# A change to a kernel

A Trainium2 kernel in Tile. Each change is traced through the code before it is run; then its result is given, and at the end why.

## The inputs

From the reference program:

~~~python
kernel_name = 'mk_metaformer_d2_conv_nchw256_4e8ece'
~~~

The reference program's inputs, by name, type and shape:

~~~text
x: float32 [2, 256, 64, 64]
L0_conv_w_qk: float32 [512, 256]
L0_conv_qk_g: float32 [512]
L0_conv_qk_b: float32 [512]
L0_conv_qk_m: float32 [512]
L0_conv_qk_v: float32 [512]
L0_conv_w_v: float32 [256, 256]
L0_conv_v_g: float32 [256]
L0_conv_v_b: float32 [256]
L0_conv_v_m: float32 [256]
L0_conv_v_v: float32 [256]
L0_conv_w_pe: float32 [256, 1, 5, 5]
L0_conv_pe_g: float32 [256]
L0_conv_pe_b: float32 [256]
L0_conv_pe_m: float32 [256]
L0_conv_pe_v: float32 [256]
L0_conv_w_proj: float32 [256, 256]
L0_conv_pr_g: float32 [256]
L0_conv_pr_b: float32 [256]
L0_conv_pr_m: float32 [256]
L0_conv_pr_v: float32 [256]
L0_ffn_U_i: float32 [256, 256]
L0_ffn_V_i: float32 [256, 256]
L0_ffn_b_i: float32 [256]
L0_ffn_U_f: float32 [256, 256]
L0_ffn_V_f: float32 [256, 256]
L0_ffn_b_f: float32 [256]
L0_ffn_U_c: float32 [256, 256]
L0_ffn_V_c: float32 [256, 256]
L0_ffn_b_c: float32 [256]
L0_ffn_U_o: float32 [256, 256]
L0_ffn_V_o: float32 [256, 256]
L0_ffn_b_o: float32 [256]
L1_conv_w_hw: float32 [32, 1, 3, 3]
L1_conv_b_hw: float32 [32]
L1_conv_w_w: float32 [32, 1, 1, 11]
L1_conv_b_w: float32 [32]
L1_conv_w_h: float32 [32, 1, 11, 1]
L1_conv_b_h: float32 [32]
L1_conv_ln_g: float32 [32]
L1_conv_ln_b: float32 [32]
L1_conv_in_proj_w: float32 [128, 32]
L1_conv_conv1d_w: float32 [64, 1, 4]
L1_conv_conv1d_b: float32 [64]
L1_conv_x_proj_w: float32 [34, 64]
L1_conv_dt_proj_w: float32 [64, 2]
L1_conv_dt_proj_b: float32 [64]
L1_conv_A_log: float32 [64, 16]
L1_conv_D: float32 [64]
L1_conv_out_proj_w: float32 [32, 64]
L1_ffn_gate_w: float32 [256, 8]
L1_ffn_gate_b: float32 [8]
L1_ffn_W1: float32 [8, 256, 512]
L1_ffn_b1: float32 [8, 512]
L1_ffn_W2: float32 [8, 512, 256]
L1_ffn_b2: float32 [8, 256]
~~~

## The kernel

This version passes the check below. Parts that the changes do not touch are left out, as marked.

~~~python
from contextlib import ExitStack
import numpy as np
import concourse.bass as bass
import concourse.tile as tile
from concourse import mybir
from concourse.bass import ds
from concourse.masks import make_identity
F32 = mybir.dt.float32
BF16 = mybir.dt.bfloat16
I32 = mybir.dt.int32
AF = mybir.ActivationFunctionType
ALU = mybir.AluOpType
AX = mybir.AxisListType
PSUM = bass.MemoryType.PSUM
P = 128
B, C, HH, WW = 2, 256, 64, 64
N = HH * WW
HEADS, HD, AREA = 8, 32, 4
NA = N // AREA
AROWS = HH // AREA
# ... lines 21 to 24 left out
GC, DI, DS, DTR = 32, 64, 16, 2
ML = 1024
E, HID = 8, 512
TB, RB = 512, 256
# ... lines 29 to 37 left out
def window(d, size, lo=0, hi=None):
    hi = size if hi is None else hi
    return max(0, -(lo + d)), min(size, hi - lo - d)
class Shared:
    def __init__(self, tc, ctx, ap):
        nc = tc.nc
        cp = ctx.enter_context(tc.tile_pool(name="shared", bufs=1))
# ... lines 45 to 57 left out
        at = COL[name].start + i
        return self.prm[lo:hi, at : at + 1]
def bn_fold(nc, pool, eps, g, b, m, v, name):
# ... lines 61 to 63 left out
    nc.scalar.activation(s, v, AF.Sqrt, bias=eps)
# ... lines 65 to 67 left out
    nc.vector.tensor_tensor(t, b, t, ALU.subtract)
    return s, t
def area_attention(tc, sh, ap):
    nc, x = tc.nc, sh.x
    NM, NQ, GH = NA // P, NA // 512, HEADS // 2
    AREAS = [(b, a) for b in range(B) for a in range(AREA)]
    FULL, HALVES = slice(0, NA), [slice(512 * h, 512 * h + 512) for h in range(NQ)]
    with ExitStack() as ctx:
        cp = ctx.enter_context(tc.tile_pool(name="a_const", bufs=1))
        p1 = ctx.enter_context(tc.tile_pool(name="a_1", bufs=1))
        p2 = ctx.enter_context(tc.tile_pool(name="a_2", bufs=2))
        p3 = ctx.enter_context(tc.tile_pool(name="a_3", bufs=3))
        ps1 = ctx.enter_context(tc.tile_pool(name="a_psum_1", bufs=3, space=PSUM))
        ps2 = ctx.enter_context(tc.tile_pool(name="a_psum_2", bufs=1, space=PSUM))
        ctx.enter_context(tc.manual_schedule())
        for i, (b, a) in enumerate(AREAS):
            eng = nc.sync if i % 2 == 0 else nc.scalar
            cut = slice(a * NA, (a + 1) * NA)
            eng.dma_start(x[:, :, b, cut], ap["x"][b, :, cut].rearrange("(c p) n -> p c n", p=P))
        w = {}
        for name in ("wq", "wk", "wv", "wpr"):
            src = ap[name].rearrange("(c p) o -> p c o", p=P)
            w[name] = cp.tile(list(src.shape), F32, name=name)
            nc.gpsimd.dma_start(w[name], src)
        ones = cp.tile([P, HD], F32, name="ones")
        nc.gpsimd.memset(ones, 1.0)
        ones_b = cp.tile([P, P], BF16, name="ones_b")
# ... lines 95 to 105 stand in the diff
            latest[0] = op.ins
        def wide():
            return ps1.tile([P, 2, 512], F32, name="ps", tag="ps")
        def bank():
            return ps2.tile([P, 512], F32, name="po", tag="po")
        def temp(name, A):
            if (name, A) not in held:
                if early[0] is not None and A == 0:
                    held[name, A] = early[0].tile([P, NA], F32, name=name)
                else:
                    held[name, A] = p3.tile([P, NA], F32, name=name, tag="tmp")
            return held[name, A]
        def project(wt, c, src, half, out):
            for k in range(2):
                nc.tensor.matmul(
                    out, wt[:, k, c * P : (c + 1) * P], src(k)[:, HALVES[half]], start=k == 0, stop=k == 1
                )
        def area(A):
            b, a = AREAS[A]
            return x[:, :, b, a * NA : (a + 1) * NA]
        def average(src, to, half):
            ps = bank()
            for c in range(2):
                nc.tensor.matmul(ps, sh.mean_w, src[c][:, HALVES[half]], start=c == 0, stop=c == 1)
            nc.scalar.copy(to[:, HALVES[half]], ps)
        def mean(A, half):
            average([area(A)[:, c] for c in range(2)], temp("pm", A), half)
        def centre(A, c, at=FULL):
            if A not in xns:
                xns[A] = p1.tile([P, 2, NA], F32, name="xn")
            mark(nc.vector.tensor_tensor(xns[A][:, c, at], area(A)[:, c, at], temp("pm", A)[:, at], ALU.subtract))
        def square(A, c, at=FULL):
            nc.scalar.activation(temp(f"sq{c}", A)[:, at], xns[A][:, c, at], AF.Square)
        def variance(A, half):
            average([temp(f"sq{c}", A) for c in range(2)], temp("var", A), half)
        def root(A, part, at=FULL):
            n = (at.stop - at.start) // 32
            if part == 0:
                turned = temp("ln_t", A)[:, at]
                mark(nc.vector.transpose(turned, temp("var", A)[:, at]))
# ... lines 146 to 152 stand in the diff
                    temp("ln_r", A)[:, at].rearrange("p (k i) -> p k i", i=32),
                    y.unsqueeze(2).to_broadcast([P, n, 32]),
                ))
        def scale(A, c, at=FULL):
            mark(nc.vector.tensor_tensor(xns[A][:, c, at], xns[A][:, c, at], temp("ln_r", A)[:, at], ALU.mult))
        def columns(t):
            return lambda k: t[:, k]
        def v_half(A, c, half):
            if A not in vhs:
                vhs[A] = p2.tile([P, 2, AROWS + 4, WW], F32, name="vh")
            ps, r0 = bank(), 2 + half * AROWS // NQ
            project(w["wv"], c, columns(xns[A]), half, ps)
            nc.scalar.activation(
                vhs[A][:, c, r0 : r0 + AROWS // NQ].rearrange("p r w -> p (r w)"), ps, AF.Identity,
                scale=s_v[:, c : c + 1], bias=t_v[:, c : c + 1],
            )
            if half == 0 and AREAS[A][1] > 0:
                nc.gpsimd.tensor_copy(vhs[A][:, c, 0:2], vhs[A - 1][:, c, AROWS : AROWS + 2])
                nc.gpsimd.tensor_copy(vhs[A - 1][:, c, AROWS + 2 :], vhs[A][:, c, 2:4])
        def v_tokens(A, c, half):
            blocks = bank().rearrange("p (m d) -> p m d", d=P)
            src = vhs[A][:, c, 2 : 2 + AROWS].rearrange("p r w -> p (r w)")
            if half == 0:
                vts[A, c] = p2.tile([P, NM, P], F32, name="vt")
            for m in range(HM):
                at = (half * HM + m) * P
                nc.tensor.transpose(blocks[:, m], src[:, at : at + P], sh.ident)
            nc.scalar.copy(vts[A, c][:, half * HM : half * HM + HM], blocks)
        def rows_of(wt, G, half, name, s, t, ps):
            A, c = GROUPS[G]
            ps = bank() if ps is None else ps
            project(wt, c, columns(xns[A]), half, ps)
            out = p2.tile([P, 512], F32, name=f"{name}{half}")
            nc.scalar.activation(out, ps, AF.Identity, scale=s[:, c : c + 1], bias=t[:, c : c + 1])
# ... lines 187 to 221 stand in the diff
            nc.tensor.matmul(
                ps, held.pop("parts").rearrange("p h k i -> p (h k i)"), ident_b, start=True, stop=True
            )
            rows = p1.tile([n, P], BF16, name="rows")
            nc.scalar.copy(rows, ps)
            mxs[G, half] = p2.tile([P, 512], BF16, name=f"mx{half}")
            for h in range(GH):
                nc.sync.dma_start(
                    mxs[G, half][HD * h : HD * h + 3].rearrange("k (i n) -> k i n", n=P),
                    rows[3 * HM * h : 3 * HM * (h + 1)],
                )
        def taps(A):
            vh, a = vhs[A], AREAS[A][1]
            for lower in range(2):
                for c in range(2):
                    if not lower:
                        acc = accs[A, c] = p1.tile([P, AROWS, WW], F32, name=f"acc{c}")
                        nc.vector.tensor_scalar(
                            acc, vh[:, c, 2 : 2 + AROWS], w_pe[:, c, 12:13], t_pe[:, c : c + 1], ALU.mult, ALU.add
                        )
                        yield
                    for k in range(25):
                        dy, dx = k // 5 - 2, k % 5 - 2
                        if dy == 0 and dx == 0 or (dy > 0) != lower:
                            continue
                        r0, r1 = window(dy, AROWS, AROWS * a, HH)
                        w0, w1 = window(dx, WW)
                        part = accs[A, c][:, r0:r1, w0:w1]
                        mark(nc.vector.scalar_tensor_tensor(
                            part, vh[:, c, 2 + r0 + dy : 2 + r1 + dy, w0 + dx : w1 + dx],
                            w_pe[:, c, k : k + 1], part, ALU.mult, ALU.add,
                        ))
                        yield
        def add_taps(A, c):
# ... lines 256 to 271 stand in the diff
                at = slice(HD * h, HD * h + 3)
                nc.tensor.matmul(
                    tiles[h // 2][:, h % 2], ones_b[at], mxs[G, n][at],
                    start=True, stop=False, tile_position=(HD * h, 0),
                )
            for h in range(GH):
                nc.tensor.matmul(
                    tiles[h // 2][:, h % 2], k[head(h), m % HM * P : (m % HM + 1) * P], qs[G, n][head(h)],
                    start=False, stop=True, tile_position=(HD * h, 0),
                )
            exs = []
            for i in range(2):
                exs.append(pe.tile([P, 2, 512], F32, name=f"ex{i}{m % 2}", bufs=1 if m % 2 else 3))
                nc.scalar.activation(exs[i], tiles[i], AF.Exp, scale=HD**-0.5)
            return exs
        values_of = [None]
        def on_columns(to, h, lhs, exs, first, last):
            nc.tensor.matmul(
                to[head(h)], lhs, exs[h // 2][:, h % 2], start=first, stop=last, tile_position=(0, HD * h)
            )
        def values(G, n, m, exs):
            A, c = GROUPS[G]
            if m == 0:
                values_of[0] = ps2.tile([P, 512], F32, name="av_o")
            for h in range(GH):
                on_columns(values_of[0], h, vts[A, c][:, m, head(h)], exs, m == 0, m == NM - 1)
            if m == NM - 1:
                if n == 0:
                    ys[A, c] = p3.tile([P, NA], F32, name="y")
                nc.scalar.copy(ys[A, c][:, HALVES[n]], values_of[0])
        def sums(G, n, half, pairs):
            ps = bank()
            for i, exs in enumerate(pairs):
                for h in range(GH):
                    on_columns(ps, h, ones, exs, i == 0, i == len(pairs) - 1)
            if half == 0:
                held["sum"] = p1.tile([P, 512], F32, name="sum")
                nc.scalar.copy(held["sum"], ps)
# ... lines 310 to 316 stand in the diff
            nc.vector.transpose(
                total.rearrange("p (k i) -> p k i", i=32), small.unsqueeze(2).to_broadcast([P, 512 // 32, 32])
            )
            mark(nc.vector.tensor_tensor(y, y, total, ALU.mult))
        with ExitStack() as own:
            early[0] = own.enter_context(tc.tile_pool(name="a_early", bufs=1))
            def fold(name, k):
                cols = sh.prm[:, COL[name]].rearrange("p (f k) -> p f k", k=k)
                return bn_fold(nc, cp, sh.eps5, *(cols[:, f] for f in range(4)), name)
            s_qk, t_qk = fold("qk", 4)
            s_v, t_v = fold("v", 2)
            s_pe, t_pe = fold("pe", 2)
            s_pr, t_pr = fold("pr", 2)
            for half in range(2):
                mean(0, half)
            def norm(at, half):
# ... lines 333 to 336 left out
                variance(0, half)
                yield
                root(0, 0, at)
                yield
                root(0, 1, at)
                for c in range(2):
                    scale(0, c, at)
                yield
            first, second = (norm(at, half) for half, at in enumerate(HALVES))
# ... lines 346 to 350 left out
            for _ in first:
                pass
            query(0, 0, wide()[:, 0])
            key(0, 0, wide()[:, 0])
# ... lines 355 to 361 left out
            for _ in second:
                pass
            v_tokens(0, 0, 0)
            maxima(0, 3)
            key(0, 1, wide()[:, 0])
            nc.scalar.activation(p1.tile([P, 1], F32, name="idle"), sh.eps5, AF.Exp)
            v_half(0, 0, 1)
            maxima(0, 4)
            v_half(0, 1, 1)
            maxima(0, 5)
            query(1, 0)
            maxima(0, 6)
            key(1, 0)
            maxima(0, 7)
            join(0, 0, nc.vector)
            place(0, 0)
            v_tokens(0, 0, 1)
            query(0, 1)
            w_pe = cp.tile([P, 2, 25], F32, name="w_pe")
            for c in range(2):
                every = sh.prm[:, COL["w_pe"]].rearrange("p (c k) -> p c k", c=2)
# ... lines 383 to 395 stand in the diff
                2: [(1, v_half, 1, 0)], 3: [(1, v_half, 0, 1)], 4: [(1, v_half, 1, 1)],
                6: [(-1, output, 1, 1)], 7: [(1, v_tokens, 0, 0)], 8: [(1, v_tokens, 0, 1)],
                10: [(2, mean, 0)], 14: [(2, mean, 1)],
            },
        ]
        LATE_AROUND = [
# ... lines 402 to 416 stand in the diff
        }
        AHEAD = {t: [(1, t + 2)] if t < 14 else [(2, t - 14)] for t in range(16)}
        order = [(0, 8 + i) for i in range(8)] + [(1, i) for i in range(16)]
        AHEAD_FIRST = dict(AHEAD)
        for t in range(14):
            AHEAD_FIRST[t] = [order.pop(0) for _ in range(2 if t < 10 else 1)]
        TAPS = [
            [1, 0, 0, 2, 2, 2, 2, 1, 0, 0, 1, 2, 2, 2, 3, 2],
            [2, 0, 2, 2, 3, 2, 2, 1, 1, 0, 3, 2, 3, 2, 2, 1],
        ]
        TAPS_FIRST = [
            [0] * 10 + [1, 2, 3, 2, 3, 2],
            [2, 0, 2, 2, 3, 3, 3, 2, 2, 0, 3, 3, 3, 3, 3, 3],
        ]
        def works(G, t, *tables):
            A, c = GROUPS[G]
            mine, around = tables
            plan = [(f, G + k, a, len(GROUPS)) for k, f, *a in mine.get(t, ())]
            plan += [(f, A + k, a, len(AREAS)) for k, f, *a in around.get(t, ())]
            for f, at, a, end in plan:
                if 0 <= at < end:
                    f(at, *a)
        pending, due, pairs, odd = None, {}, [], None
        at_end = mybir.DependencyInfo(mybir.DependencyClass.Sync, mybir.DependencyReason.DATA)
        conv = iter(())
        for g in range(16 * len(GROUPS)):
            G, t = divmod(g, 16)
            A, c = GROUPS[G]
            n, m = divmod(t, NM)
            new = G == 0
            if t == 0 and c == 0:
                conv = taps(A)
            if g == 16 * len(GROUPS) - 3:
                for co in range(2):
                    to = area(A)[:, co]
                    nc.vector.tensor_scalar(to, to, t_pr[:, co : co + 1], None, ALU.add)
            exs = scores(G, n, m)
            if pending is not None:
                values(*pending)
            works(G, t, SMALL_FIRST if new else SMALL, {})
            mm, before = None, latest[0]
            for k, at in (AHEAD_FIRST if new else AHEAD).get(t, ()):
                if G + k < len(GROUPS):
                    mm = maxima(G + k, at)
            pair = None
            if m % 2:
                pair = (pairs[-1][0], exs[0])
# ... lines 464 to 471 stand in the diff
                next(conv, None)
            works(G, t, FIRST if new else MINE, AROUND[c])
            if g in due:
                sums(*due.pop(g))
            works(G, t, LATE_FIRST if new else LATE, LATE_AROUND_FIRST if new else LATE_AROUND[c])
            pending = G, n, m, exs
            if m % 2:
                odd = exs[1]
                if m % 4 == 3:
                    due[g + 2] = G, n, m // 4, pairs
                    pairs = pairs[-1:]
            else:
                pairs = (pairs if m % 4 else []) + [exs]
        nc.gpsimd.tensor_tensor(pairs[-1][1], pairs[-1][1], odd, ALU.add)
        values(*pending)
        last = len(AREAS) - 1
        acc = accs.pop((last, 1)).rearrange("p r w -> p (r w)")
        for half, at in enumerate(HALVES):
# ... lines 490 to 492 left out
            y = ys[last, 1][:, at]
            nc.vector.tensor_tensor(y, y, acc[:, at], ALU.add)
            outs = [wide()[:, 0] for _ in range(2)]
            for k in range(2):
                for co, ps in enumerate(outs):
                    nc.tensor.matmul(
                        ps, w["wpr"][:, k, co * P : (co + 1) * P], ys[last, k][:, at], start=k == 0, stop=k == 1
                    )
            for co, ps in enumerate(outs):
                to = area(last)[:, co, at]
                nc.vector.scalar_tensor_tensor(to, ps, s_pr[:, co : co + 1], to, ALU.mult, ALU.add)
def root_steps(nc, pool, v, shape, eps, name="ir"):
    a, f, t = (pool.tile(shape, F32, name=f"{name}_{n}") for n in "aft")
# ... lines 506 to 514 left out
    for _ in range(3):
# ... lines 516 to 520 left out
def three_parts(nc, pool, rest, name):
    shape = list(rest.shape)
    parts = pool.tile(shape, BF16, name=name)
    nc.vector.memset(parts, 0.0)
    part = pool.tile(shape, BF16, name=f"{name}_part")
    for i in range(3):
        nc.vector.tensor_copy(part, rest)
        nc.vector.tensor_copy(parts[32 * i : 32 * i + 1], part[32 * i : 32 * i + 1])
        if i < 2:
            nc.vector.tensor_tensor(rest, rest, part, ALU.subtract)
    return parts
def recurrence(tc, sh, ap, mx, chunks):
    nc, x, tok = tc.nc, sh.x, sh.tok
    xn, xrows = mx.xn, mx.xrows
    M, K = B * CH, 4
    AFTER, EARLY = STEPS - 16, 4
    with ExitStack() as ctx:
        cp = ctx.enter_context(tc.tile_pool(name="r_const", bufs=1))
# ... lines 539 to 542 left out
        bias = cp.tile([P, 2, 3], F32, name="bias")
        nc.gpsimd.tensor_copy(bias, sh.prm[:, COL["lb"]].rearrange("p (c g) -> p c g", g=3))
        nc.gpsimd.tensor_scalar(bias[:, :, 0:2], bias[:, :, 0:2], 0.5, None, ALU.mult)
# ... lines 546 to 555 left out
        def turn_step(to, j):
            for c in range(2):
                nc.tensor.transpose(to[:, c * P : c * P + P], by_step[:, c, j], sh.ident)
        def back_step(to, xt):
            for c in range(2):
                nc.tensor.transpose(to[:, c], xt[:, c], sh.ident)
        def normalise(tag, steps, again):
            with ExitStack() as own:
                wp = own.enter_context(tc.tile_pool(name=f"r_norm{tag}", bufs=3))
                pt = own.enter_context(tc.tile_pool(name=f"r_psum_t{tag}", bufs=2, space=PSUM))
                pb = own.enter_context(tc.tile_pool(name=f"r_psum_b{tag}", bufs=2, space=PSUM))
                own.enter_context(tc.manual_schedule())
                def turn(j):
# ... lines 569 to 572 left out
                    turned = pt.tile([P, K, C], F32, name="turned")
                    for k in range(K):
                        turn_step(turned[:, k], j + k)
                    nc.scalar.copy(xr, turned)
                    nc.sync.dma_start(by_rows[:, j : j + K], xr)
                    return xr
                def measure(xr):
# ... lines 580 to 586 left out
                    nc.scalar.activation(inv, mv[:, :, 1], AF.Sqrt, bias=sh.eps5)
                    return xr, mv, inv
                def scale(xr, mv, inv):
# ... lines 590 to 593 left out
                    for k in range(K):
                        xt = wp.tile([P, 2, P], F32, name="xt", bufs=4)
                        eng = nc.gpsimd if k == K - 1 else nc.vector
                        at = xr[:, k].rearrange("p (c m) -> p c m", c=2)
                        eng.tensor_scalar(xt, at, inv[:, k : k + 1], less[:, k : k + 1], ALU.mult, ALU.add)
# ... lines 599 to 601 left out
                ready, last = measure(raw.pop(0)), None
                for g, j in enumerate(steps):
                    if g + 2 < len(steps):
                        raw[g + 2] = turn(steps[g + 2])
                    now, ready = ready, measure(raw.pop(g + 1)) if g + 1 < len(steps) else None
                    back = scale(*now)
                    for _ in range(3):
                        next(factors, None)
                    if last is not None:
# ... lines 611 to 617 left out
        def run(pool, ps, m, xin, h, hc, houts, beside=None, ahead=None):
# ... lines 619 to 629 left out
            for j, out in enumerate(houts):
                out = out() if callable(out) else out
                for c in range(2) if h is not None else ():
# ... lines 633 to 638 left out
                turned = beside.turn(j - 1) if beside is not None and j else None
                if ahead is not None:
# ... lines 641 to 643 left out
                for c in range(2):
                    t = pool.tile([P, 3, m], F32, name=f"t{c}")
                    for g in reversed(GATES):
                        nc.scalar.activation(t[:, g], now[c][:, g, :m], AF.Tanh, bias=bias[:, c, g : g + 1])
                    cell = pool.tile([P, m], F32, name=f"cell{c}")
                    nc.vector.scalar_tensor_tensor(cell, t[:, 0], 1.0, t[:, 2], ALU.add, ALU.mult)
                    if hc is not None:
                        nc.vector.tensor_tensor(cell, cell, hc[:, c], ALU.add)
                    th = pool.tile([P, m], F32, name=f"th{c}")
                    nc.scalar.activation(th, cell, AF.Tanh, scale=0.5)
                    nc.vector.scalar_tensor_tensor(out[:, c], t[:, 1], 1.0, th, ALU.add, ALU.mult)
                    nc.vector.scalar_tensor_tensor(hc_new[:, c], out[:, c], 0.5, cell, ALU.mult, ALU.mult)
                if turned is not None:
                    beside.add(j - 1, turned)
                    beside.tick(j > 56)
                if ahead is not None:
                    ahead.after(j)
                h, hc = out, hc_new
            if beside is not None:
                beside.add(len(houts) - 1, beside.turn(len(houts) - 1))
            return h, hc
        class Ahead:
            def __init__(self, xp, ps):
# ... lines 667 to 670 left out
                self.turned, self.rows, self.xt = [], {}, {}
                self.roots, self.main = iter(()), False
            def bank(self):
                return self.ps.tile([P, 2, C], F32, name="two", tag="two")
            def back(self, j):
# ... lines 676 to 680 left out
                for j0 in range(4 * (j - 1), 4 * j, 2) if 0 < j <= AFTER // 4 else ():
                    two = self.bank()
                    for k in range(2):
                        turn_step(two[:, k], j0 + k)
                    self.turned.append((j0, two))
                if j >= WARM - EARLY:
                    self.turn_back(j - WARM + EARLY)
            def turn_back(self, q):
                two = self.bank().rearrange("p c k -> p (c k)")[:, :C].rearrange("p (c m) -> p c m", c=2)
                back_step(two, self.xt.pop(q))
                self.kept = q, two
            def after(self, j):
# ... lines 693 to 695 left out
                if self.main:
                    if EARLY <= j + 3 < AFTER:
                        self.scale(j + 3)
                    for _ in range(4):
                        next(self.roots, None)
                    return
                for j0, two in self.turned:
# ... lines 703 to 712 left out
                self.turned = []
                if j == 2:
                    self.roots = self.root(0, 8)
                if j == AFTER // 4:
                    self.roots = self.root(8, AFTER)
                    load_tokens()
                for _ in range(3):
                    next(self.roots, None)
                if WARM - EARLY - 1 <= j < WARM:
                    q = j - (WARM - EARLY - 1)
                    if q < EARLY:
                        self.scale(q)
            def scale(self, q):
# ... lines 726 to 730 left out
            def root(self, j0, j1):
# ... lines 732 to 737 left out
        class Beside:
# ... lines 739 to 741 left out
            def turn(self, j):
                turned = self.ps.tile([P, 2, C], F32, name="two", tag="two")[:, 0]
                for c in range(2):
                    nc.tensor.transpose(turned[:, c * P : c * P + P], xs[:, c, j], sh.ident)
                return turned
            def add(self, j, turned):
# ... lines 748 to 750 left out
                nc.vector.scalar_tensor_tensor(tok[:, j], turned, 0.5, tok[:, j], ALU.mult, ALU.add)
                nc.vector.bn_stats(stats, tok[:, j])
                nc.vector.bn_aggr(self.mv[:, j - self.start], stats)
                if j + 1 in self.ends:
                    self.roots.append(self.root(self.start, j + 1, self.mv))
                    self.start = j + 1
            def root(self, j0, j1, mv):
# ... lines 758 to 761 left out
                else:
                    y = self.pool.tile([P, n], F32, name="last")
                    nc.scalar.activation(y, mv[:, :n, 1], AF.Sqrt, bias=sh.eps6)
# ... lines 765 to 768 left out
                nc.vector.tensor_scalar(mx.more[:, part], y, 1.0, None, ALU.add)
                self.norms += [(j0 + i, inv[:, i : i + 1]) for i in range(n)]
                yield
            def norm(self):
                w, inv = self.norms.pop(0)
                nc.scalar.activation(
                    xn[:, :, 1 + w], tok[:, w, P:], AF.Identity, scale=inv, bias=mx.less[:, w : w + 1]
                )
                self.left.append(w)
            def add_norm(self):
                w = self.left.pop(0)
                mx.add_norm(nc.vector, w)
                nc.vector.bn_stats(mx.half[:, w, 0], tok[:, w, :P])
            def step(self):
                if self.roots and next(self.roots[0], self) is self:
                    self.roots.pop(0)
            def tick(self, fast=False):
                if self.left:
                    self.add_norm()
                for _ in range(1 + fast):
# ... lines 789 to 791 left out
            def rest(self):
# ... lines 793 to 798 left out
        if chunks:
# ... lines 800 to 826 left out
            beside.rest()
            for i, t in enumerate((h, hc)):
                nc.vector.tensor_tensor(guess[:, i], guess[:, i], t, ALU.subtract)
# ... lines 830 to 843 left out
        with ExitStack() as own:
# ... lines 845 to 865 left out
            beside.rest()
# ... lines 867 to 869 left out
def states_off(tc, guess, one, flag, ps):
# ... lines 871 to 877 left out
    nc.vector.tensor_reduce(good, off, AX.X, ALU.add)
# ... lines 879 to 884 left out
class Mixers:
    def __init__(self, tc, ctx, sh, ap, half, xrows):
        self.tc, self.sh, self.ap = tc, sh, ap
        nc = tc.nc
        BC, BD = B * GC, B * DI
        cp = ctx.enter_context(tc.tile_pool(name="m_const", bufs=1))
# ... lines 891 to 896 left out
        self.more = cp.tile([P, WW], F32, name="more")
        self.less = cp.tile([P, WW], F32, name="less")
        self.half = half
# ... lines 900 to 915 left out
    def begin(self):
# ... lines 917 to 919 left out
        at = 4 * B * DI
        self.parts = []
        for n in ("w_xdt", "w_dtp"):
            self.parts.append(free[: B * DTR, at : at + B * DI])
            nc.sync.dma_start(self.parts[-1], ap[n])
            at += B * DI
        self.rest = free[:96, at : at + 3 * GC]
        nc.sync.dma_start(self.rest, ap["b_conv"].partition_broadcast(96))
    def prepare(self, tp, both):
# ... lines 929 to 935 left out
        nc.tensor.matmul(both, *self.parts, start=True, stop=True)
        nc.vector.tensor_copy(self.w_dt, both)
        nc.vector.tensor_copy(self.b_conv, three_parts(nc, tp, self.rest, "bc_parts"))
# ... lines 939 to 941 left out
        for b in range(B):
            nc.gpsimd.tensor_copy(
                self.spread[:, :, DI * b : DI * (b + 1)],
                unit[:, DS * b : DS * (b + 1)].unsqueeze(2).to_broadcast([96, DS, DI]),
# ... lines 946 to 952 left out
    def add_norm(self, eng, w):
        part = self.sh.tok[:, w, :P]
        eng.tensor_scalar(part, part, self.more[:, w : w + 1], self.less[:, w : w + 1], ALU.mult, ALU.add)
    def convolutions(self, pool, ps):
        nc, xn, tok = self.tc.nc, self.xn, self.sh.tok
        def bank(name):
            return ps().tile([P, 512], F32, name=name, tag="m")
        def begin(at, n):
            pc = bank("pc").rearrange("p (c w) -> p c w", w=WW)[:, :n]
            bias = self.b_conv[:, at : at + n].unsqueeze(2).to_broadcast([96, n, WW])
            nc.tensor.matmul(pc, self.ones, bias, start=True, stop=False, skip_group_check=True)
            return pc
        def end(at, pc):
            for h in range(0, pc.shape[1], 4):
                got = pool.tile([P, 4, WW], F32, name="got", bufs=2)
                nc.scalar.copy(got, pc[:, h : h + 4])
                to = tok[:, :, P + at + h : P + at + h + 4]
                nc.gpsimd.tensor_tensor(to, to, got.rearrange("p c w -> p w c"), ALU.add)
# ... lines 971 to 974 left out
        def along(at, n, w, taps, lo):
            pc = begin(at, n)
            for c in range(n):
                for k in range(taps):
                    for b in range(B):
                        rows = slice(64 * b, 64 * b + 64)
                        nc.tensor.matmul(
                            pc[rows, c], w[rows, taps * c + k], xn[rows, at + c, lo + k : lo + k + WW],
                            start=False, stop=k == taps - 1, tile_position=(64 * b, 64 * b), skip_group_check=True,
                        )
            return lambda: end(at, pc)
        def turn(at):
            pt = bank("pt").rearrange("p (i m) -> p i m", m=P)
            for c in range(8):
                h, i = divmod(c, 4)
                nc.tensor.matmul(
                    pt[64 * h : 64 * h + 64, i], xn[:, at + c, 1 : 1 + WW], self.sh.ident,
                    start=True, stop=True, tile_position=(0, 64 * h),
                )
            turned = self.turned = pool.tile([P, 4, P], F32, name="turned")
            return lambda: nc.scalar.copy(turned, pt)
        def across(at, w):
            pcs = [begin(at + 4 * h, 4) for h in range(2)]
            for i in range(4):
                for h in range(2):
                    rows = slice(64 * h, 64 * h + 64)
                    nc.tensor.matmul(
                        pcs[h][:, i], self.turned[rows, i], w[rows, i], start=False, stop=True,
                        tile_position=(64 * h, 0), skip_group_check=True,
# ... lines 1004 to 1013 left out
        bands = [at for at, _ in pieces if at is not None]
        ready = [fetch(*bands.pop(0))]
        for at, work in pieces:
            w = ready.pop(0) if at is not None else None
            if not ready and bands:
                ready.append(fetch(*bands.pop(0)))
            rest = work(w)
            yield
            rest()
            yield
    def centre(self, pool, lo, hi, wide):
# ... lines 1025 to 1028 left out
        nc.vector.tensor_reduce(m, halves, AX.X, ALU.add)
        nc.vector.tensor_scalar(m, m, 1.0 / GC, None, ALU.mult)
        yield
        wide.tensor_tensor(halves, halves, m.unsqueeze(3).to_broadcast(all_), ALU.subtract)
        sq = pool.tile(all_, F32, name=f"c_sq{n}")
        if wide is nc.gpsimd:
# ... lines 1035 to 1038 left out
        nc.vector.tensor_reduce(v, sq, AX.X, ALU.add)
        if wide is nc.gpsimd:
            nc.vector.tensor_scalar(v, v, 1.0 / GC, None, ALU.mult)
            *_, v = root_steps(nc, pool, v, few, 1e-5)
        else:
            nc.scalar.activation(v, v, AF.Sqrt, scale=1.0 / GC, bias=self.sh.eps5)
            nc.vector.reciprocal(v, v)
        yield
        wide.tensor_tensor(halves, halves, v.unsqueeze(3).to_broadcast(all_), ALU.mult)
        yield
    def run(self, left, check=None):
        tc, sh, ap, tok = self.tc, self.sh, self.ap, self.sh.tok
        nc, xn = tc.nc, self.xn
        BC, BD, CN = B * GC, B * DI, ML // P
        c_rows = self.c_rows
        with ExitStack() as ctx:
            p1 = ctx.enter_context(tc.tile_pool(name="m_1", bufs=1))
            p2 = ctx.enter_context(tc.tile_pool(name="m_2", bufs=2))
            pt = ctx.enter_context(tc.tile_pool(name="m_t", bufs=1))
# ... lines 1058 to 1060 left out
            conv = self.convolutions(p1, lambda: psum[0])
            def bank(name):
                return psum[0].tile([P, 512], F32, name=name, tag="m")
            def temp(name):
                tag = "wm" if name == "rows" and temps[-1] is pt else name
# ... lines 1066 to 1069 left out
            def before_line(now, before):
                xl = now["xl"] = p2.tile([P, 4 + ML], F32, name="xl")
                if before is None:
# ... lines 1073 to 1076 left out
            def line(now, i):
                now["line"] = []
                for h in range(2):
                    part = bank("part")
                    now["line"].append(part)
                    for c in range(4):
                        at = CN * i + 4 * h + c
                        for half in range(2):
                            for b in range(B):
                                r = slice(64 * b, 64 * b + 64)
                                to = part[GC * b : GC * (b + 1), c * P : (c + 1) * P]
                                lo = 1 + GC * half
                                nc.tensor.matmul(
                                    to.rearrange("p (r h) -> p r h", h=2)[:, :, half],
                                    xn[r, 3 * GC + at, lo : lo + GC], sh.ident[r, r],
                                    start=True, stop=True, tile_position=(64 * b, GC * b),
                                )
            def line_out(now, apart):
                g, b_ = (sh.col(n, 0, 0, BC) for n in ("ln_g", "ln_b"))
                for h, part in enumerate(now.pop("line")):
                    for up in range(2):
                        to = now["xl"][BC * up : BC * (up + 1), 3 + up + 512 * h : 3 + up + 512 * (h + 1)]
                        if apart and up:
                            nc.vector.tensor_scalar(to, part[:BC], g, b_, ALU.mult, ALU.add)
                        else:
                            nc.scalar.activation(to, part[:BC], AF.Identity, scale=g, bias=b_)
            def gate(now, at):
                pz = now["pz", at.start] = bank("pz")
                to = slice(3 + at.start, 3 + at.stop)
                nc.tensor.matmul(pz, self.w_in[:BC, BD : 2 * BD], now["xl"][:BC, to], start=True, stop=True)
            def gate_out(now):
                zs = now["zs"] = p1.tile([P, ML], F32, name="zs")
                each_half(lambda at: nc.scalar.activation(zs[:, at], now.pop(("pz", at.start)), AF.Silu))
            def inner(now, at):
                pu = now["pu", at.start] = bank("pu")
                for k in range(2):
                    to = slice(3 + at.start - 2 * k, 3 + at.stop - 2 * k)
                    nc.tensor.matmul(pu, self.w_u[:, k], now["xl"][:, to], start=k == 0, stop=k == 1)
            def inner_out(now):
                u = now["u"] = p1.tile([P, ML], F32, name="u")
                each_half(
                    lambda at: nc.scalar.activation(u[:, at], now.pop(("pu", at.start)), AF.Silu, bias=sh.col("c1_b"))
                )
            def b_and_c(now, at):
                pbc = now["pbc", at.start] = bank("pbc")
                nc.tensor.matmul(pbc, self.w_bc, now["u"][:, at], start=True, stop=True)
            def b_first(now, copy):
                now["b"], now["bc"] = p2.tile([96, ML], BF16, name="s_b"), temp("rows")
# ... lines 1125 to 1128 left out
            def b_rest(now, at):
                pbc, s = now["pbc", at.start], now["b"]
                nc.vector.tensor_tensor(now["bc"][:96, at], pbc[:96], s[:, at], ALU.subtract)
# ... lines 1132 to 1134 left out
            def b_third(now, eng):
                third = now["b"][64:96]
                eng.tensor_tensor(third, now["bc"][64:96], third, ALU.subtract)
            def step_sizes(now, at):
                pd = now["pd", at.start] = bank("pd")
                nc.tensor.matmul(pd, self.w_dt, now["u"][:, at], start=True, stop=True)
            def absolute(now):
                e, _ = now["e"], now["top"] = temp("e"), temp("top")
                each_half(
                    lambda at: nc.scalar.activation(e[:, at], now["pd", at.start], AF.Abs, bias=sh.col("dt_b"))
                )
            def positive(now, at, apart):
                pd = now.pop(("pd", at.start))
                if apart:
                    nc.vector.tensor_scalar(now["top"][:, at], pd, sh.col("dt_b"), 0.0, ALU.add, ALU.max)
                else:
                    nc.scalar.activation(now["top"][:, at], pd, AF.Relu, bias=sh.col("dt_b"))
            def exponent(now, add=True):
                now["wm"] = temp("wm")
                nc.scalar.activation(now["e"], now["e"], AF.Exp, scale=-1.0)
                if add:
                    nc.scalar.activation(now["wm"], now["e"], AF.Identity, bias=self.unit[:, 0:1])
            def logarithm(now, less=False):
                wm = now["wm"]
                now["delta"] = p2.tile([P, ML], F32, name="delta")
                nc.scalar.activation(now["delta"], wm, AF.Ln)
                if less:
                    nc.scalar.activation(wm, wm, AF.Identity, bias=self.unit[:, 1:2])
            def lost(now, eng):
                eng.tensor_tensor(now["e"], now["e"], now["wm"], ALU.subtract)
            def found(now, eng):
                eng.tensor_tensor(now["delta"], now["delta"], now["e"], ALU.add)
            def whole(now, eng):
                eng.tensor_tensor(now["delta"], now["delta"], now["top"], ALU.add)
            def times_u(now, eng):
                now["du"] = p2.tile([P, ML], F32, name="du")
                eng.tensor_tensor(now["du"], now["delta"], now["u"], ALU.mult)
            parts = [{} for _ in range(N // ML)]
            first = parts[0]
            last = len(parts) - 1
            with ExitStack() as own:
# ... lines 1176 to 1182 left out
                for _ in range(3):
# ... lines 1184 to 1196 left out
                for _ in others:
# ... lines 1198 to 1219 left out
                temps.pop()
            ps = psum[0] = ctx.enter_context(tc.tile_pool(name="m_psum", bufs=2, space=PSUM))
            p3 = ctx.enter_context(tc.tile_pool(name="m_3", bufs=2))
            p4 = ctx.enter_context(tc.tile_pool(name="m_4", bufs=4))
            steps = [(i, n) for i in range(len(parts)) for n in range(DS)]
            checks = iter(()) if check is None else check(ps)
# ... lines 1226 to 1256 left out
            def skip(i):
                parts[i]["y"] = ps.tile([P, ML], F32, name="yp", bufs=1)
# ... lines 1259 to 1264 left out
            def put(i, lo, hi):
                y = parts[i]["zs"]
                po = parts[i]["po"] = bank("po").rearrange("p (c w) -> p c w", w=WW)[:, : hi - lo]
                for c in range(lo, hi):
                    for half in range(2):
                        for b in range(B):
                            r = slice(64 * b, 64 * b + 64)
                            mine = y[r, c * P : (c + 1) * P].rearrange("p (r h) -> p r h", h=2)[:, :, half]
# ... lines 1273 to 1276 left out
            def put_out(i, lo, hi):
                at = P + 3 * GC + CN * i
                to = tok[:, :, at + lo : at + hi].rearrange("p w c -> p c w")
                nc.vector.tensor_tensor(to, to, parts[i].pop("po"), ALU.add)
            def beside(i, n):
                now, new = parts[i], parts[i + 1] if i < last else None
# ... lines 1283 to 1350 left out
def experts(tc, sh, ap, out, half, left):
    nc, tok = tc.nc, sh.tok
    NH, T, K = HID // P, B * N, TB // P
    NBLK = 2 * T // RB + E - 1
    TILES, J = T // P, RB // P
    OFTEN = 2 * T // RB + E // 2
    NB = NBLK + NBLK % 2
    with ExitStack() as ctx:
        cp = ctx.enter_context(tc.tile_pool(name="e_const", bufs=1))
# ... lines 1360 to 1376 left out
        place = cp.tile([P, RB], BF16, name="place")
# ... lines 1378 to 1399 left out
        held = ctx.enter_context(ExitStack())
# ... lines 1401 to 1407 left out
        def normalise(p2, logits, halves):
            with ExitStack() as own:
                ps = own.enter_context(tc.tile_pool(name="e_psum_n", bufs=2, space=PSUM))
                pg = own.enter_context(tc.tile_pool(name="e_psum_g", bufs=1, space=PSUM))
                pn = own.enter_context(tc.tile_pool(name="e_n", bufs=2))
# ... lines 1413 to 1423 left out
                def turn(g):
                    turned = ps.tile([P, 2, K, P], F32, name="turned")
# ... lines 1426 to 1448 left out
                def scale(g):
# ... lines 1450 to 1470 left out
                def take_gates(q, pe):
                    mine = pn.tile([P, TB], F32, name="by_expert_s", bufs=1)
# ... lines 1473 to 1555 left out
        def route():
            with ExitStack() as own:
                p1 = own.enter_context(tc.tile_pool(name="e_r1", bufs=1))
# ... lines 1559 to 1563 left out
                with tc.tile_pool(name="e_n2", bufs=4) as p2:
# ... lines 1565 to 1570 left out
                rest = ps.tile([P, E * TILES], F32, name="rest")
                turned = both.rearrange("p t e -> p e t")
# ... lines 1573 to 1596 left out
                slots = p1.tile([P, TILES, 2], F32, name="slots")
# ... lines 1598 to 1655 left out
        def run_blocks(lo, hi):
            with ExitStack() as own:
                p2 = own.enter_context(tc.tile_pool(name="e_b2", bufs=2))
                p3 = own.enter_context(tc.tile_pool(name="e_b3", bufs=3))
# ... lines 1660 to 1688 left out
                    py = ps.tile([P, J, C], F32, name="py")
# ... lines 1690 to 1746 left out
        def combine():
            with ExitStack() as own:
                p2 = own.enter_context(tc.tile_pool(name="e_c2", bufs=3))
                p4 = own.enter_context(tc.tile_pool(name="e_c4", bufs=5))
                ps = own.enter_context(tc.tile_pool(name="e_psum_c", bufs=3, space=PSUM))
                for g in range(T // TB):
# ... lines 1753 to 1759 left out
                    po = ps.tile([P, 2, P, K], F32, name="po")
# ... lines 1761 to 1770 left out
                    parts = [slice(0, 2)] if g < T // TB - 1 else [slice(0, 1), slice(1, 2)]
# ... lines 1772 to 1784 left out
def body(tc, ap, out):
    with ExitStack() as ctx:
        sh = Shared(tc, ctx, ap)
        area_attention(tc, sh, ap)
        own = ctx.enter_context(tc.tile_pool(name="statistics", bufs=1))
        half = own.tile([P, WW, 2, 6], F32, name="half")
# ... lines 1791 to 1819 left out
    for to in range(HH):
# ... lines 1821 to 1893 left out
~~~

## The check

Each version is built for the chip and then run in the instruction-level simulator with its race detector on. The run must end, and the outputs must be finite and agree with the reference within bounds. A version can fail by a data race, a semaphore race, a deadlock, NaN or inf, wrong values, a read of memory that it has not written, or a refusal by the build. The simulator fills memory that was never written with NaN and refuses most reads of bytes that still belong to an earlier tile. Tile gives a tile its slot at its first write; tiles of one tag take their slots in the order in which the code first writes them, while other ready work may be reordered; a deadlock over slots is found when the kernel is built. The race detector takes semaphore waits and drains, with what follows from them, as order. Queue order serves between TensorE's matmuls and transposes, except in the row-tile case below; on another engine it does not order a compute instruction's write after an earlier compute instruction's read, whatever the distance. It also counts as data races, when nothing orders them, two engines on one PSUM bank and 32-partition quadrant, reads included; two matmuls from different row tiles of one tiling mode into one bank and quadrant; and two Pool instructions in which different Q7 cores both read or both write the same 16 partitions, the cores being counted from each operand's start partition. A wait on an engine's compute instruction covers its earlier compute instructions. Most reads of SBUF or PSUM bytes last written under another tensor's name are refused, padding included.

## Change 1, to the kernel above

~~~diff
--- before.py
+++ after.py
@@ -95,11 +95,11 @@
         nc.gpsimd.memset(ones_b, 1.0)
         ident_b = cp.tile([P, P], BF16, name="ident_b")
         nc.gpsimd.tensor_copy(ident_b, sh.ident)
-        held, xns, vhs, vts, qs, ks, mxs, accs, ys, nms = ({} for _ in range(10))
+        held, xns, vhs, vts, qs, ks, kds, mxs, accs, ys, nms = ({} for _ in range(11))
         GROUPS = [(A, c) for A in range(len(AREAS)) for c in range(2)]
         HM = NM // NQ
         early = [None]
-        minus_half = cp.tile([P, NA // 32], F32, name="minus_half")
+        minus_half = cp.tile([P, 1], F32, name="minus_half")
         nc.gpsimd.memset(minus_half, -0.5)
         latest = [None]
         def mark(op):
@@ -146,7 +146,7 @@
                 t = turned.rearrange("p (k i) -> p k i", i=32)[:, :, 0]
                 y = held["root", at.start] = p1.tile([P, NA // 32], F32, name="root")[:, :n]
                 nc.gpsimd.tensor_scalar(y, t, 1e-6, None, ALU.add)
-                nc.gpsimd.tensor_tensor(y, y, minus_half[:, :n], ALU.pow)
+                nc.gpsimd.tensor_tensor(y, y, minus_half.to_broadcast([P, n]), ALU.pow)
             else:
                 y = held.pop(("root", at.start))
                 mark(nc.vector.transpose(
@@ -187,35 +187,55 @@
             return out
         def query(G, half, ps=None):
             if half == 0:
-                nms[G] = p3.tile([P, NQ, GH, NM], F32, name="nm")
+                nms[G] = p2.tile([P, NQ, GH, NM], F32, name="nm")
             qs[G, half] = rows_of(w["wq"], G, half, "q", s_qk, t_qk, ps)
         def key(G, half, ps=None):
             ks[G, half] = rows_of(w["wk"], G, half, "k", s_qk[:, 2:4], t_qk[:, 2:4], ps)
         def head(h):
             return slice(HD * h, HD * h + HD)
+        def key_difference(G):
+            kds[G] = p1.tile([P, 512], F32, name="kd")
+            nc.gpsimd.tensor_tensor(kds[G], ks[G, 1], ks[G, 0], ALU.subtract)
         CHUNKS = [(i, n) for n in range(NQ) for i in range(HM)]
         CHUNKS += [(i, n) for i in range(HM, NM) for n in range(NQ)]
         def maxima(G, at):
-            i, n = CHUNKS[at]
+            i, n = CHUNKS[at] if G == 0 else divmod(at, 2)
+            keys = ks[G, n] if G == 0 else ks[G, 0] if n else kds[G]
             tiles = [wide(), wide()]
             for h in range(GH):
                 mm = nc.tensor.matmul(
                     tiles[h // 2][:, h % 2], qs[G, i // HM][head(h), i % HM * P : (i % HM + 1) * P],
-                    ks[G, n][head(h)], start=True, stop=True, tile_position=(HD * h, 0),
+                    keys[head(h)], start=True, stop=True, tile_position=(HD * h, 0),
                 )
-            for j in range(2):
-                nc.vector.tensor_reduce(
-                    nms[G][:, n, 2 * j : 2 * j + 2, i], tiles[j], AX.X, ALU.max, negate=True
-                )
+            if G == 0:
+                for j in range(2):
+                    nc.vector.tensor_reduce(
+                        nms[G][:, n, 2 * j : 2 * j + 2, i], tiles[j], AX.X, ALU.max, negate=True
+                    )
+            elif n == 0:
+                held["more"] = [p1.tile([P, 2, 512], F32, name=f"more{j}") for j in range(2)]
+                for j in range(2):
+                    nc.scalar.activation(held["more"][j], tiles[j], AF.Relu)
+            else:
+                for h in range(GH):
+                    more = held["more"][h // 2][:, h % 2]
+                    nc.vector.tensor_tensor_reduce(
+                        more, tiles[h // 2][:, h % 2], more, -1.0, 3.0e38, ALU.add, ALU.min,
+                        accum_out=nms[G][:, 0, h, i : i + 1],
+                    )
             return mm.ins
         def join(G, half, eng=nc.gpsimd):
             nm = nms[G][:, :, :, HM * half : HM * half + HM]
             rest = p1.tile([P, GH, HM], F32, name="rest")
             parts = held["parts"] = p1.tile([P, GH, 3, HM], BF16, name="parts")
-            nc.vector.tensor_tensor(rest, nm[:, 0], nm[:, 1], ALU.min)
+            least = nm[:, 0]
+            if G == 0:
+                nc.vector.tensor_tensor(rest, nm[:, 0], nm[:, 1], ALU.min)
+                least = rest
             for i in range(2):
-                eng.tensor_copy(parts[:, :, i], rest)
-                eng.tensor_tensor(rest if i == 0 else parts[:, :, 2], rest, parts[:, :, i], ALU.subtract)
+                eng.tensor_copy(parts[:, :, i], least)
+                eng.tensor_tensor(rest if i == 0 else parts[:, :, 2], least, parts[:, :, i], ALU.subtract)
+                least = rest
         def place(G, half):
             n = GH * 3 * HM
             ps = bank()[:n, :P]
@@ -256,16 +276,12 @@
             y = ys[A, c]
             mark(nc.vector.tensor_tensor(y, y, accs.pop((A, c)).rearrange("p r w -> p (r w)"), ALU.add))
         def output(A, co, half):
-            ps = bank()
+            ps, to = bank(), area(A)[:, co, HALVES[half]]
             project(w["wpr"], co, lambda k: ys[A, k], half, ps)
-            if half == 0:
-                held["o", co] = p1.tile([P, NA], F32, name="o")
-            nc.scalar.activation(
-                held["o", co][:, HALVES[half]], ps, AF.Identity, scale=s_pr[:, co : co + 1], bias=t_pr[:, co : co + 1]
-            )
-        def residual(A, co):
-            o = held.pop(("o", co))
-            mark(nc.vector.tensor_tensor(area(A)[:, co], area(A)[:, co], o, ALU.add))
+            mark(nc.vector.scalar_tensor_tensor(to, ps, s_pr[:, co : co + 1], to, ALU.mult, ALU.add))
+        def shift(A, co):
+            to = area(A)[:, co]
+            nc.scalar.activation(to, to, AF.Identity, bias=t_pr[:, co : co + 1])
         def scores(G, n, m):
             tiles, k = [wide(), wide()], ks[G, m // HM]
             for h in range(GH):
@@ -310,7 +326,7 @@
                 return
             y, total = ys[GROUPS[G]][:, HALVES[n]], held.pop("sum")
             nc.vector.tensor_tensor(total, total, ps, ALU.add)
-            turned = p1.tile([P, 512], F32, name="turned")
+            turned = pairs[-1][0][:, 0]
             nc.vector.transpose(turned, total)
             small = p1.tile([P, 512 // 32], F32, name="small")
             nc.vector.reciprocal(small, turned.rearrange("p (k i) -> p k i", i=32)[:, :, 0])
@@ -383,13 +399,13 @@
                 nc.vector.tensor_scalar(w_pe[:, c], every[:, c], s_pe[:, c : c + 1], None, ALU.mult)
             early[0] = None
         pe = ctx.enter_context(tc.tile_pool(name="a_ex", bufs=1))
-        MINE = {0: [(1, query, 1)], 11: [(2, query, 0)], 12: [(2, key, 0)], 15: [(2, key, 1)]}
+        MINE = {0: [(1, query, 1)], 11: [(2, query, 0)], 12: [(2, key, 0)], 13: [(2, key, 1)]}
         SMALL = {1: [(0, place, 1)], 9: [(1, place, 0)]}
-        LATE = {5: [(1, join, 0)], 13: [(1, join, 1)]}
+        LATE = {5: [(1, join, 0)], 13: [(1, join, 1), (2, key_difference)]}
         AROUND = [
             {
-                2: [(0, v_tokens, 1, 0)], 3: [(0, v_tokens, 1, 1)], 4: [(1, variance, 0)],
-                6: [(1, variance, 1)], 7: [(-1, output, 0, 0)], 8: [(-1, output, 0, 1)],
+                1: [(-1, shift, 0)], 2: [(0, v_tokens, 1, 0)], 3: [(0, v_tokens, 1, 1)], 4: [(1, variance, 0)],
+                5: [(-1, shift, 1)], 6: [(1, variance, 1)], 7: [(-1, output, 0, 0)], 8: [(-1, output, 0, 1)],
                 10: [(-1, output, 1, 0)], 14: [(1, v_half, 0, 0)],
             },
             {
@@ -402,15 +418,17 @@
             {
                 0: [(1, centre, 0)], 1: [(1, square, 0)], 2: [(1, centre, 1), (-1, add_taps, 1)],
                 3: [(1, square, 1)], 6: [(1, root, 0)],
-                8: [(1, root, 1), (1, scale, 0)], 9: [(-1, residual, 0)], 10: [(1, scale, 1)],
+                8: [(1, root, 1), (1, scale, 0)], 10: [(1, scale, 1)],
             },
-            {7: [(-1, residual, 1)], 15: [(0, add_taps, 0)]},
+            {15: [(0, add_taps, 0)]},
         ]
         FIRST = {
-            0: [(1, key, 1)], 1: [(1, query, 1)], 11: [(2, query, 0)], 12: [(2, key, 0)], 15: [(2, key, 1)],
+            0: [(1, key, 1)], 1: [(1, query, 1)], 11: [(2, query, 0)], 12: [(2, key, 0)], 13: [(2, key, 1)],
         }
         SMALL_FIRST = {5: [(0, place, 1)], 9: [(1, place, 0)]}
-        LATE_FIRST = {3: [(0, join, 1)], 7: [(1, join, 0)], 13: [(1, join, 1)]}
+        LATE_FIRST = {
+            0: [(1, key_difference)], 3: [(0, join, 1)], 7: [(1, join, 0)], 13: [(1, join, 1), (2, key_difference)],
+        }
         LATE_AROUND_FIRST = {
             1: [(1, centre, 0)], 2: [(1, centre, 1), (1, square, 0)], 3: [(1, square, 1)],
             6: [(1, root, 0)], 8: [(1, root, 1), (1, scale, 0)], 9: [(1, scale, 1)],
@@ -464,8 +482,9 @@
             elif odd is not None:
                 pair = (pairs[-1][1], odd)
             if pair is not None:
-                add = nc.gpsimd.tensor_tensor(pair[0], *pair, ALU.add)
-                if mm is not None:
+                mine = new or m % 2
+                add = (nc.gpsimd if mine else nc.vector).tensor_tensor(pair[0], *pair, ALU.add)
+                if mm is not None and mine:
                     tc.add_manual_dep(add.ins, mm.name, at_end, reason="beside the reductions")
                     tc.add_manual_dep(add.ins, before.name, at_end, reason="beside the reductions")
             for _ in range((TAPS_FIRST if A == 0 else TAPS)[c][t]):
~~~

### Trace

1. The diff, in order.
 - `kds` is added to the dictionaries. `minus_half` shrinks from `[P, NA // 32]` to `[P, 1]` and is read through `to_broadcast([P, n])` in the Pool `pow`.
 - `nms` moves from `p3` (bufs=3) to `p2` (bufs=2).
 - `key_difference` writes a `p1` tile `kd` `[P, 512]` on Pool.
 - `maxima` takes new keys for G > 0. Tiles `more0` and `more1` `[P, 2, 512]` are written by ScalarE, then read by `tensor_tensor_reduce`, which accumulates into `nms[G][:, 0, h, i]`.
 - `join` reads `nm[:, 0]` directly for G > 0.
 - `output` accumulates from PSUM into x. `residual` goes and `shift` comes; tile `o` is gone.
 - `turned` becomes `pairs[-1][0][:, 0]`, and its `p1` tile is gone.
 - Tables: `(2, key, 1)` moves from t=15 to t=13, `key_difference` is added at 13 (and at 0 in LATE_FIRST), and `shift` at 1 and 5.
 - Some pair adds go to VectorE, with the manual dependency only for Pool.

2. `minus_half`: its memset covers the whole `[P, 1]` tile. The broadcast view is `[P, n]`, the same shape as `y`. The operand is in SBUF and every byte read is written. Closed.

3. Arithmetic of `maxima` for G=1. With `divmod(at, 2)`, at=0 gives i=0, n=0 with keys `kds`, so the tiles hold q·(k1−k0) and `more` = max(q·k1−q·k0, 0). at=1 gives i=0, n=1 with keys `ks[G, 0]`. The sum q·k0 + more is max(q·k0, q·k1), and scale −1 with a running min from 3.0e38 gives the negated maximum. One input is in PSUM and the other in SBUF, which keeps the Trainium skill's limit (PSUM page) of one PSUM tensor input for a VectorE instruction. at=15 gives i=7, n=1. All eight values of i are filled in `nms[G][:, 0]`, and `nms[G][:, 1]` is not read for G > 0. Closed.

4. `join`: for G=0, `least = rest` throughout, which is the old arithmetic. For G > 0, i=0 writes parts 0 from nm and rest = nm − part0; then `least = rest`, part1 = rest and part2 = rest − part1. Shapes are `[P, 4, 4]` everywhere. Group 1's first half needs at 0..7. AHEAD_FIRST issues (0,8)..(0,15) at t=0..3 and (1,0)..(1,7) at t=4..7, and the join is LATE at 7. The second half ends with at=15 at t=13, and its join is LATE at 13. Closed.

5. Does `kd` exist before its first reader? For group 1, FIRST[0] runs `key(1, 1)`, LATE_FIRST[0] makes the difference, and the first reader is at t=4. For group 2, the first reader is `maxima(2, 0)` at t=14 of G=0. `key(2, 0)` is at 12, `key(2, 1)` at 13 and the difference LATE at 13. In trace order the tile exists. The single `kd` slot was last read by `maxima(1, 14)` at t=12, before the new write. Closed for `kd`.

6. Which slot does the moved `key(2, 1)` take? `rows_of` writes `out = p2.tile([P, 512], F32, name=f"{name}{half}")`, so the tile is `k1` in pool `a_2`, bufs=2. Writers of `k1` in order:
 - `ks[0, 1]`, from `key(0, 1)` before the loop: first slot.
 - `ks[1, 1]`, from FIRST[0]: second slot.
 - `ks[2, 1]`, now at t=13 of G=0: it must take the slot of `ks[0, 1]`.

7. Is `ks[0, 1]` finished by t=13? NA=1024, NM=8, NQ=2, HM=4. `scores(G, n, m)` takes `ks[G, m // HM]`. At t=12, 13, 14, 15 (n, m) is (1,4), (1,5), (1,6), (1,7), and m // 4 = 1 in each. In the loop, `exs = scores(G, n, m)` precedes `works(G, t, FIRST ...)`. When `key(2, 1)` is issued at t=13, scores of t=12 and 13 have been issued, while those of t=14 and t=15 still have to read `ks[0, 1]`. The old place, t=15, came after the last of these reads. By contrast `key(2, 0)` at t=12 follows the last read of `ks[0, 0]` at t=11, so that one is sound.

8. Could the write of `ks[2, 1]` simply be delayed past t=15? Its writer is `nc.scalar.activation(out, ps, AF.Identity, ...)`. The slot is released only after every access of `ks[0, 1]`, including the t=15 matmuls. The block enters `tc.manual_schedule()`. If ScalarE keeps code order, the exps of t=14 stand behind this activation. The scores of t=15 need two `ps` slots out of three, so they need earlier exps to have released theirs. That closes a cycle.

9. Does reordering of ready work avoid it? `maxima(2, 0)` at t=14 multiplies by `kds[2]`, computed from `ks[2, 1]`. Its tiles come from `wide()`, tag `ps`, and their first writes precede those of the t=15 `scores` tiles of the same tag. The chain is: the `ks[2, 1]` write waits for the t=15 scores; those scores' `ps` tiles come after `maxima(2, 0)`'s `ps` tiles; that matmul waits for `kds[2]`; `kds[2]` waits for `ks[2, 1]`. The cycle stands whatever other work is moved, because tiles of one tag are first written in code order. It is a wait cycle over slots, not a race, since the slot is never handed over early.

10. Remaining places. `nms` with two buffers: `nms[2]` is first written at `maxima(2, 1)`, t=15 of G=0, and `nms[0]` was last read by `join(0, 1)` at t=3. Sound.
 - `turned` in the exs tile: `sums` runs its matmuls over `pairs` first, and the later pair add touches `pairs[-1][1]`, not `[0]`. `values` of that even tile was issued earlier. Sound.
 - `shift(A−1, 0)` at t=1 precedes `output(A−1, 0, ·)` at 7 and 8, and `shift(·, 1)` at 5 precedes 10. The last area gets its shift from `tensor_scalar` at three steps before the end. Sound.
 - Pair adds on VectorE use two SBUF operands that both start at partition 0, so no quadrant mismatch arises.
 - Space: `kd` (2 KiB) and `more` (8 KiB) per partition arrive; `o` (two of 4 KiB if both are kept under one name, at least 4), `turned` (2 KiB) and one small `nm` leave. The total cannot be formed from the printed lines.

11. Weighing. The slot cycle on `k1` is certain on every order and is met first in group 0 at t=13 to 15. The build resolves slots, so it should show there as a deadlock. No earlier refusal follows from the printed operands; a space refusal is possible only through lines left out. Forecast: a deadlock over the third live `k1` tile in a two-buffer pool.

Verdict before the run: it deadlocks (chance of passing: 4 in 100).

### Result

The version deadlocked.

~~~text
DeadlockException: Deadlock detected!
Tile po_973 (needed by I-974, InstMatmult from kernel.py::305) is waiting for a slot of tag 'po' (without tag= or offset=, a tile's tag is its name) of pool 'a_psum_2' (bufs=1); all of that tag's slots are held by po_968.
Tile k1_971 (needed by I-972, InstActivation from kernel.py::186) is waiting for a slot of tag 'k1' (without tag= or offset=, a tile's tag is its name) of pool 'a_2' (bufs=2); all of that tag's slots are held by k1_263, k1_385.
If the tiles on a line above must be live at the same time, raise bufs= for their tag or give some of them another tag.
  line 1909, in kernel: with tile.TileContext(nc) as tc:
~~~

## Trying a fix

Steps 6 to 9 found it: `k1_971` is `ks[2, 1]`; `k1_263` and `k1_385` are `ks[0, 1]` and `ks[1, 1]`. `po_973` only queues behind `po_968`. `key(2, 1)` must return to t=15, and everything using its difference must follow; a third buffer would cost space.

~~~diff
--- before.py
+++ after.py
@@ -400,7 +400,7 @@
             early[0] = None
         pe = ctx.enter_context(tc.tile_pool(name="a_ex", bufs=1))
-        MINE = {0: [(1, query, 1)], 11: [(2, query, 0)], 12: [(2, key, 0)], 13: [(2, key, 1)]}
+        MINE = {0: [(1, query, 1)], 11: [(2, query, 0)], 12: [(2, key, 0)], 15: [(2, key, 1)]}
         SMALL = {1: [(0, place, 1)], 9: [(1, place, 0)]}
-        LATE = {5: [(1, join, 0)], 13: [(1, join, 1), (2, key_difference)]}
+        LATE = {7: [(1, join, 0)], 15: [(1, join, 1), (2, key_difference)]}
         AROUND = [
             {
@@ -424,9 +424,9 @@
         ]
         FIRST = {
-            0: [(1, key, 1)], 1: [(1, query, 1)], 11: [(2, query, 0)], 12: [(2, key, 0)], 13: [(2, key, 1)],
+            0: [(1, key, 1)], 1: [(1, query, 1)], 11: [(2, query, 0)], 12: [(2, key, 0)], 15: [(2, key, 1)],
         }
         SMALL_FIRST = {5: [(0, place, 1)], 9: [(1, place, 0)]}
         LATE_FIRST = {
-            0: [(1, key_difference)], 3: [(0, join, 1)], 7: [(1, join, 0)], 13: [(1, join, 1), (2, key_difference)],
+            0: [(1, key_difference)], 3: [(0, join, 1)], 7: [(1, join, 0)], 15: [(1, join, 1), (2, key_difference)],
         }
         LATE_AROUND_FIRST = {
@@ -434,9 +434,9 @@
             6: [(1, root, 0)], 8: [(1, root, 1), (1, scale, 0)], 9: [(1, scale, 1)],
         }
-        AHEAD = {t: [(1, t + 2)] if t < 14 else [(2, t - 14)] for t in range(16)}
+        AHEAD = {t: [(1, t)] for t in range(16)}
         order = [(0, 8 + i) for i in range(8)] + [(1, i) for i in range(16)]
         AHEAD_FIRST = dict(AHEAD)
-        for t in range(14):
-            AHEAD_FIRST[t] = [order.pop(0) for _ in range(2 if t < 10 else 1)]
+        for t in range(16):
+            AHEAD_FIRST[t] = [order.pop(0) for _ in range(2 if t < 8 else 1)]
         TAPS = [
             [1, 0, 0, 2, 2, 2, 2, 1, 0, 0, 1, 2, 2, 2, 3, 2],
~~~

`ks[G + 2, 1]` is now written after the last scores on `ks[G, 1]`, and `maxima(G + 2, 0)` starts in the next group, after its difference. The first group's 24 chunks fit as 16 plus 8. Joins at 7 and 15 follow their last chunks, and places at 9 and the next 1 follow them. No tile is added. A space refusal or another fault hidden by the deadlock remains possible, but a pass is likelier. Chance of passing: 77 in 100.

The patched version passed the check.

The run confirms that the slot cycle is gone and that no space refusal follows; the patched version was not run on a chip. The patch cures the fault. It keeps `kd` and the new maxima, and gives up the two-trip lead of the next group's maxima and two of the four trips from each affected join to its place. The six edits were tested only together. That `key(2, 1)` must return to t=15 was too strong: `bufs=3` for `k1` would give `ks[2, 1]` a slot of its own at t=13, but it was not run and its space is untested.

## Why change 1 failed

The deciding rule is Tile's: a tile gets its slot at its first write, and tiles of one tag are first written in code order, so no reordering opens this cycle.

Before the change, `key(2, 1)` at t=15 followed that trip's `scores`. The maxima at t=14 and 15 were already there, but `CHUNKS` gives their first four chunks n=0, so they read `ks[2, 0]` alone. The difference made the first chunk need both halves.

On a chip. The build stops while the instructions are being ordered, so no program exists and nothing reaches a chip.

The trace in hindsight. The forecast of the trace was right. Steps 6, 7 and 9 decided it and hold. Step 8 rested on ScalarE keeping code order; step 9 did not need it. The trace did not foresee the wait on `po`: by its number, just before `k1_971`, `po_968` is the bank of `key(2, 1)` itself, held until the blocked activation has read it. The message does not list the `ps` link of step 9, which is read from the code.

Step 10, "the later pair add touches `pairs[-1][1]`": with `due[g + 2]`, that add is issued at g+1, before `sums`; its being in `[1]` is true.

Step 10, "two of 4 KiB if both are kept under one name": `o` was one name in a `bufs=1` pool, so one slot of 4 KiB.

The patched version keeps `more`, `kd`, the reuse for `turned` and `shift`; the doubt about space and those accesses are settled for the check.

To carry over. When a change produces a tile of a tag with `bufs=n` earlier, list the last readers of the tile n generations back, and check whether any of them is issued after the new writer. If one is, and the tag's other slots stay held until then, the write waits for it; it is a deadlock when that reader in turn waits for the new tile, as here through a shared tag behind work that needs it.
